# A change to a kernel

A Trainium2 kernel in raw Bass. Each change is traced through the code before it is run; then its result is given, and at the end why.

## The reference

~~~python
import numpy as np
import jax
import jax.numpy as jnp
def _softmax(x, axis=-1):
    return jax.nn.softmax(x, axis=axis)
def _gelu(x):
    return jax.nn.gelu(x, approximate=True)
def _silu(x):
    return jax.nn.silu(x)
def _sigmoid(x):
    return jax.nn.sigmoid(x)
def _layernorm(x, axis=-1, eps=1e-05):
    m = jnp.mean(x, axis=axis, keepdims=True)
    v = jnp.var(x, axis=axis, keepdims=True)
    return (x - m) / jnp.sqrt(v + eps)
def _scatter_add(tgt, idx, src, axis=0):
    return tgt.at[idx].add(src)
def _segment_sum(src, seg, n):
    return jax.ops.segment_sum(src, seg, n)
kernel_name = 'mk_adj_resnorm_d1_adj_r2_415a81'
def setup_inputs(seed: int=0):
    np.random.seed(seed)
    _w = jnp.asarray
    def _rec_inputs():
        import jax
        import jax.numpy as jnp
        _gk = jax.random.key(seed)
        x = 0.0002279 + 0.9999 * jax.random.normal(jax.random.fold_in(_gk, 1), (4096, 128), jnp.float32)
        _a = jax.random.bernoulli(jax.random.fold_in(_gk, 2), 0.00195312, (4096, 4096))
        _a = jnp.logical_or(_a, jnp.swapaxes(_a, -1, -2))
        _a = jnp.logical_or(_a, jnp.eye(4096, dtype=bool))
        adj = _a.astype(jnp.int32)
        return (x, adj)
    x, adj = _rec_inputs()
    def _L0_gnn_setup():
        import jax, jax.numpy as jnp
        import numpy as np
        N, D = (4096, 128)
        key = jax.random.key(seed)
        k1, k2, k3 = jax.random.split(key, 3)
        adj = jax.random.randint(k1, (N, N), 0, 2, dtype=jnp.int32)
        emb = jax.random.normal(k2, (N, D), dtype=jnp.float32)
        attn = jax.random.normal(k3, (2 * D, 1), dtype=jnp.float32)
        return {'adj': adj, 'emb': emb, 'attn': attn}
    _L0_gnn_all = _L0_gnn_setup()
    _L0_gnn_in = {k: v for k, v in _L0_gnn_all.items() if k in ('attn',)}
    del _L0_gnn_all
    return {'x': x, 'adj': adj, 'L0_gnn_attn': _L0_gnn_in['attn']}
def reference(x, adj, L0_gnn_attn):
    import jax
    import jax.numpy as jnp
    def _L0_gnn_ref(adj, emb, attn):
        import jax, jax.numpy as jnp
        import numpy as np
        N, D = (4096, 128)
        d = emb.shape[1]
        s_i = emb @ attn[:d]
        s_j = emb @ attn[d:]
        e = jax.nn.leaky_relu(s_i + s_j.T, negative_slope=0.2)
        neg_inf = jnp.float32(-1000000000.0)
        e = e + jnp.where(adj > 0, jnp.float32(0.0), neg_inf)
        alpha = jax.nn.softmax(e, axis=1)
        return alpha @ emb
    x = _layernorm(x + _L0_gnn_ref(adj, x, L0_gnn_attn), axis=-1)
    return x
_drawn_inputs = setup_inputs
def setup_inputs(seed=0):
    import zlib
    import numpy as np
    out = dict(_drawn_inputs(seed))
    spreads = {}
    factors = {}
    for name, (base, spread) in spreads.items():
        noise = np.random.default_rng([zlib.crc32(name.encode()), seed]).standard_normal(out[name].shape)
        drawn = base * np.exp(spread * noise) if base else spread * noise
        out[name] = jnp.asarray(drawn.astype(out[name].dtype))
    for name, factor in factors.items():
        out[name] = (out[name] * factor).astype(out[name].dtype)
    return out
~~~

## The kernel

This version passes the check below.

~~~python
import concourse.bass as bass
from concourse import mybir
from contextlib import ExitStack
def gat_kernel(nc: bass.Bass, x: bass.AP, adj: bass.AP, attn: bass.AP, out: bass.AP):
    fp32 = mybir.dt.float32
    i32 = mybir.dt.int32
    u8 = mybir.dt.uint8
    u32 = mybir.dt.uint32
    ALU = mybir.AluOpType
    ACT = mybir.ActivationFunctionType
    X = mybir.AxisListType.X
    P = 128
    N, D = x.shape
    DEN = D - 1
    Q = 4
    B = 32
    K = 4
    F = N // (Q * B * K)
    QC = N // Q
    TILES = N // P
    CHUNKS = TILES
    T = 8
    STRIPES = 4
    SC = CHUNKS // STRIPES
    LOW_HALF = (0, 1)
    HIGH_HALF = (2, 3)
    BLOCKS = TILES // K
    PIECES = 4
    PC = CHUNKS // PIECES
    PF = F // PIECES
    ALL_PIECES = BLOCKS * PIECES
    RUN = QC // PIECES
    ADJ_SLOTS = 5
    PROD_SLOT = 3
    XT_SLOT = 4
    BYTE_SLOTS = 3
    MASK_SLOTS = 6
    W_SLOTS = 12
    BY_DVE = 1
    SECOND_HALF_AT = 3
    HALVED = (0, 1, 2, 3, 4)
    TURN_AT = 5
    FIRST_TURN_AT = PC - 1
    TURN_BACK_AT = 6
    RESIDUAL_AT = 19
    TAKE_SUMS_AT = [4, 9, 13, 18, 22, 27, 31]
    SUM_ROWS_IN = 3
    NORMALISE_IN = 4
    LAST = 8
    FINAL_GROUPS = [slice(0, 2), slice(2, 3), slice(3, 4)]
    EARLY = len(FINAL_GROUPS) - 2
    FINAL = TILES - K
    NORM_GROUPS = FINAL // K
    S_J_BY_ACT = 2
    SLOPE = 0.2
    EPS = 1e-5
    NEG_INF = -1e9
    LEAST = 1e-37
    MOST = 1e28
    BANK = 512
    RB = N // BANK
    XT_BANK = 4
    MAX_BANK = 4
    WARM_BANK = 2
    ATTN_J_BANK = 0
    ATTN_I_BANK = 1
    S_I_BANK = [3, 2, 1, 0, 5, 6, 7, 4]
    SUM_BANK = [3, 2]
    BACK_BANK = [1, 0]
    X_CUTS = [0, SC, 2 * SC, CHUNKS]
    X_PARTS = len(X_CUTS) - 1
    IN_FLIGHT = 3
    WARM = 14
    adj_v = adj.rearrange("(r f b k) (q u c) -> f u q b k r c", r=Q, f=F, b=B, k=K, q=Q, u=PIECES)
    x_v = x.rearrange("(q f b k) d -> q b f (k d)", q=Q, f=F, b=B, k=K)
    out_v = out.rearrange("(q f b k) d -> f q b (k d)", q=Q, f=F, b=B, k=K)
    xi_v = x.rearrange("(t p) d -> p t d", p=P)
    with ExitStack() as ctx:
        def sb(name, shape, dt):
            return ctx.enter_context(nc.sbuf_tensor(name, shape, dt))
        def sem(name):
            return ctx.enter_context(nc.semaphore(name))
        adj_in = sb("adj_in", [P, ADJ_SLOTS, K, Q, RUN], i32)
        mask_bytes = sb("mask_bytes", [P, BYTE_SLOTS, K, Q, RUN], u8)
        mask_t = sb("mask_t", [P, MASK_SLOTS, PF, K * P, K], u8)
        weights = sb("weights", [P, W_SLOTS, K * P], fp32)
        x_raw = sb("x_raw", [P, CHUNKS, D], fp32)
        xj = sb("xj", [P, CHUNKS, D], fp32)
        sums = sb("sums", [P, K * P], fp32)
        neg_last = sb("neg_last", [P, CHUNKS], fp32)
        last_x = sb("last_x", [P, CHUNKS], fp32)
        q_row = sb("q_row", [P, N], fp32)
        unused = sb("unused", [P, K, D], fp32)
        attn_row_in = sb("attn_row_in", [1, 2 * D], fp32)
        attn_iw = sb("attn_iw", [P, P], fp32)
        attn_j = sb("attn_j", [P, D], fp32)
        ident = sb("ident", [P, P], fp32)
        ones = sb("ones", [P, P], fp32)
        s_j = sb("s_j", [P, CHUNKS], fp32)
        below_max = sb("below_max", [P, CHUNKS], fp32)
        r_j = sb("r_j", [P, CHUNKS], fp32)
        d_j = sb("d_j", [P, CHUNKS], fp32)
        smax = sb("smax", [P, 3], fp32)
        rden = sb("rden", [P, T], fp32)
        total = sb("total", [P, T], fp32)
        neg_mean = sb("neg_mean", [P, T], fp32)
        square_sum = sb("square_sum", [P, T], fp32)
        variance = sb("variance", [P, T], fp32)
        half = sb("half", [P, T], fp32)
        rstd = sb("rstd", [P, T], fp32)
        half_moments = sb("half_moments", [P, T, 6], fp32)
        moments = sb("moments", [P, T, 2], fp32)
        deviations = sb("deviations", [P, T], fp32)
        offset = sb("offset", [P, T], fp32)
        eps = sb("eps", [P, 1], fp32)
        worst = sb("worst", [P, T + 2], fp32)
        again = sb("again", [1, 1], i32)
        rows = adj_in[:, :, :, :, :].rearrange("p s k r c -> p s (k r c)")
        adj_rows = rows[:, 0, :]
        scores = rows[:, 1, :].bitcast(fp32)
        leaky = rows[:, 2, :].bitcast(fp32)
        turned = rows[:, 3, :].bitcast(fp32)
        spare = rows[:, 4, :].bitcast(fp32)
        prod = rows[:, PROD_SLOT, :].bitcast(fp32).rearrange("p (c d) -> p c d", d=D)
        xT = rows[:, XT_SLOT, :].bitcast(fp32)
        y = spare[:, 0:2 * D].rearrange("p (s d) -> p s d", d=D)
        attn_row = spare[:, 2 * D:3 * D]
        s_i = spare[:, 3 * D:3 * D + TILES]
        attn_col = spare[:, 4 * D:4 * D + 1]
        neg_max = spare[:, 4 * D + 2:4 * D + 4]
        den = spare[:, 4 * D + 4:4 * D + 6]
        deviation = spare[:, 4 * D + 6:4 * D + 8]
        probs = turned[:, 0:BANK]
        probs_t = turned[:, BANK:2 * BANK]
        x_staged = scores[:, 0:BANK]
        s_j_row = q_row
        xi = x_raw
        psum = ctx.enter_context(nc.psum_tensor("psum", [P, 8, BANK], fp32))
        banks = [psum[:, i, :] for i in range(8)]
        x_loaded = [sem(f"x_loaded{part}") for part in range(X_PARTS)]
        attn_loaded = sem("attn_loaded")
        adj_loaded = [sem(f"adj_loaded{i}") for i in range(ADJ_SLOTS)]
        stored = sem("stored")
        ident_zeroed = sem("ident_zeroed")
        consts_ready = sem("consts_ready")
        ones_ready = sem("ones_ready")
        attn_j_in_psum = sem("attn_j_in_psum")
        attn_i_in_psum = sem("attn_i_in_psum")
        attn_j_ready = sem("attn_j_ready")
        attn_wide = sem("attn_wide")
        xT_in_psum = sem("xT_in_psum")
        xT_ready = sem("xT_ready")
        s_i_in_psum = sem("s_i_in_psum")
        products_ready = sem("products_ready")
        s_j_ready = sem("s_j_ready")
        s_j_by_act_ready = sem("s_j_by_act_ready")
        first_bytes_ready = sem("first_bytes_ready")
        half_bytes_ready = sem("half_bytes_ready")
        act_half_ready = sem("act_half_ready")
        half_mask_ready = sem("half_mask_ready")
        row_max_ready = sem("row_max_ready")
        max_spread = sem("max_spread")
        max_found = sem("max_found")
        below_max_ready = sem("below_max_ready")
        max_scaled = sem("max_scaled")
        factors_ready = sem("factors_ready")
        neg_last_ready = sem("neg_last_ready")
        last_x_ready = sem("last_x_ready")
        q_ready = sem("q_ready")
        xj_scaled = sem("xj_scaled")
        bytes_ready = sem("bytes_ready")
        mask_ready = sem("mask_ready")
        weights_ready = sem("weights_ready")
        weights_used = sem("weights_used")
        tile_summed = sem("tile_summed")
        sums_ready = sem("sums_ready")
        turned_back = sem("turned_back")
        den_ready = sem("den_ready")
        rden_ready = sem("rden_ready")
        y_ready = sem("y_ready")
        total_ready = sem("total_ready")
        mean_ready = sem("mean_ready")
        squares_ready = sem("squares_ready")
        half_moments_ready = sem("half_moments_ready")
        moments_ready = sem("moments_ready")
        last_deviation_ready = sem("last_deviation_ready")
        last_rstd_ready = sem("last_rstd_ready")
        early_out_ready = sem("early_out_ready")
        last_out_ready = sem("last_out_ready")
        early_stored = sem("early_stored")
        last_stored = sem("last_stored")
        variance_ready = sem("variance_ready")
        rstd_ready = sem("rstd_ready")
        offset_ready = sem("offset_ready")
        out_ready = sem("out_ready")
        worst_ready = sem("worst_ready")
        worst_turned = sem("worst_turned")
        worst_found = sem("worst_found")
        again_ready = sem("again_ready")
        inputs_again = sem("inputs_again")
        wide_again = sem("wide_again")
        x_turned = sem("x_turned")
        x_turned_ready = sem("x_turned_ready")
        s_j_in_psum = sem("s_j_in_psum")
        s_j_row_ready = sem("s_j_row_ready")
        s_i_products = sem("s_i_products")
        adj_rows_free = sem("adj_rows_free")
        adj_rows_loaded = sem("adj_rows_loaded")
        score_step = sem("score_step")
        scores_ready = sem("scores_ready")
        probs_ready = sem("probs_ready")
        probs_turned = sem("probs_turned")
        turned_ready = sem("turned_ready")
        staged = sem("staged")
        sum_ready = sem("sum_ready")
        row_step = sem("row_step")
        mean_again = sem("mean_again")
        squares_again = sem("squares_again")
        deviation_ready = sem("deviation_ready")
        scale_ready = sem("scale_ready")
        row_out_ready = sem("row_out_ready")
        row_stored = sem("row_stored")
        def tile(t):
            return x_raw[:, t, :]
        def load_x(queue, quadrants, part):
            first, stop = X_CUTS[part], X_CUTS[part + 1]
            for q in quadrants:
                queue.dma_start(x_raw[B * q:B * (q + 1), first:stop, :].rearrange("b (f k) d -> b f (k d)", k=K),
                                x_v[q, :, first // K:stop // K, :]).then_inc(x_loaded[part], 16)
        def load_piece(queue, quadrants, g):
            if g >= IN_FLIGHT:
                landed = g - IN_FLIGHT
                queue.wait_ge(adj_loaded[landed % ADJ_SLOTS], 16 * Q * (landed // ADJ_SLOTS + 1))
            if g == PROD_SLOT:
                queue.wait_ge(row_max_ready, 1)
            elif g == XT_SLOT:
                queue.wait_ge(s_i_in_psum, RB)
            elif ADJ_SLOTS <= g < ADJ_SLOTS + BY_DVE:
                queue.wait_ge(half_bytes_ready, 1)
                queue.wait_ge(first_bytes_ready, g - ADJ_SLOTS + 1)
            elif g >= ADJ_SLOTS + BY_DVE:
                queue.wait_ge(bytes_ready, g - ADJ_SLOTS - BY_DVE + 1)
            for q in quadrants:
                queue.dma_start(adj_in[B * q:B * (q + 1), g % ADJ_SLOTS, :, :, :],
                                adj_v[g // PIECES, g % PIECES, q, :, :, :, :]).then_inc(adj_loaded[g % ADJ_SLOTS], 16)
        def store_last(queue, g, q, done):
            v = FINAL_GROUPS[g]
            f, k = (FINAL + v.start) // K, v.start % K
            n = v.stop - v.start
            queue.dma_start(out_v[f, q, :, k * D:(k + n) * D],
                            x_raw[B * q:B * (q + 1), FINAL + v.start:FINAL + v.stop, :].rearrange("b k d -> b (k d)")
                            ).then_inc(done, 16)
        def slot_of(n, c):
            return (n * CHUNKS + c) % W_SLOTS
        block = ctx.enter_context(nc.Block())
        @block.sync
        def _(sp):
            sp.dma_start(attn_row_in[:], attn[:, :].rearrange("d o -> o d")).then_inc(attn_loaded, 16)
            for part in range(X_PARTS):
                load_x(sp, LOW_HALF, part)
            for g in range(ALL_PIECES):
                load_piece(sp, LOW_HALF, g)
            for g in range(EARLY):
                sp.wait_ge(early_out_ready, g + 1)
                for q in LOW_HALF:
                    store_last(sp, g, q, last_stored)
            for g in range(EARLY, len(FINAL_GROUPS)):
                sp.wait_ge(last_out_ready, g - EARLY + 1)
                for q in LOW_HALF:
                    store_last(sp, g, q, last_stored)
            sp.wait_ge(again_ready, 1)
            with sp.If(sp.value_load(again[0:1, 0:1], min_val=0, max_val=1) > 0):
                sp.wait_ge(stored, 16 * Q * NORM_GROUPS)
                sp.wait_ge(early_stored, 16 * len(HIGH_HALF) * EARLY)
                sp.wait_ge(last_stored, 16 * (Q * len(FINAL_GROUPS) - len(HIGH_HALF) * EARLY))
                sp.dma_start(xi[:], xi_v).then_inc(inputs_again, 16)
                sp.dma_start(attn_col, attn[D:2 * D, :]).then_inc(inputs_again, 16)
                sp.dma_start(attn_row, attn[0:D, :].rearrange("d o -> o d").broadcast_to([P, D])).then_inc(inputs_again, 16)
                with sp.Fori(0, TILES) as t:
                    sp.wait_ge(adj_rows_free, t + 1)
                    sp.dma_start(adj_rows, adj[bass.ds(t * P, P), :]).then_inc(adj_rows_loaded, 16)
            sp.wait_ge(early_stored, 16 * len(HIGH_HALF) * EARLY)
            sp.wait_ge(last_stored, 16 * (Q * len(FINAL_GROUPS) - len(HIGH_HALF) * EARLY))
        @block.gpsimd
        def _(pool):
            nc.gpsimd.memset(ident[:], 0.0).then_inc(ident_zeroed, 1)
            pool.wait_ge(ident_zeroed, 1)
            nc.gpsimd.affine_select(out=ident[:], in_=ident[:], compare_op=ALU.not_equal, fill=1.0, base=0,
                                    pattern=[[-1, P]], channel_multiplier=1).then_inc(consts_ready, 1)
            nc.gpsimd.memset(half[:], -0.5)
            nc.gpsimd.memset(eps[:], EPS)
            nc.gpsimd.memset(rden[:], 0.0)
            nc.gpsimd.memset(worst[:], 0.0).then_inc(worst_ready, 1)
            pool.wait_ge(products_ready, STRIPES)
            nc.gpsimd.tensor_scalar(neg_last[:], x_raw[:, :, DEN], -1.0, 0.0, ALU.mult, ALU.add).then_inc(neg_last_ready, 1)
            pool.wait_ge(neg_last_ready, 1)
            pool.wait_ge(factors_ready, 1)
            nc.gpsimd.tensor_tensor(last_x[:], neg_last[:], d_j[:], ALU.mult).then_inc(last_x_ready, 1)
            for g in range(NORM_GROUPS):
                pool.wait_ge(total_ready, g + 1)
                nc.gpsimd.tensor_scalar(neg_mean[:, 0:K], total[:, 0:K], -1.0 / D, 0.0, ALU.mult, ALU.add).then_inc(mean_ready, 1)
                pool.wait_ge(squares_ready, g + 1)
                nc.gpsimd.tensor_scalar(variance[:, 0:K], square_sum[:, 0:K], 1.0 / D, EPS, ALU.mult, ALU.add).then_inc(variance_ready, 1)
                pool.wait_ge(variance_ready, g + 1)
                nc.gpsimd.tensor_tensor(rstd[:, 0:K], variance[:, 0:K], half[:, 0:K], ALU.pow).then_inc(rstd_ready, 1)
                pool.wait_ge(rstd_ready, g + 1)
                nc.gpsimd.tensor_tensor(offset[:, 0:K], neg_mean[:, 0:K], rstd[:, 0:K], ALU.mult).then_inc(offset_ready, 1)
                pool.wait_ge(out_ready, g + 1)
                for q in range(Q):
                    pool.dma_start(out_v[g, q, :, :],
                                   x_raw[B * q:B * (q + 1), g * K:(g + 1) * K, :].rearrange("b k d -> b (k d)")).then_inc(stored, 16)
            for g, v in enumerate(FINAL_GROUPS[:EARLY]):
                pool.wait_ge(moments_ready, v.stop)
                nc.gpsimd.tensor_scalar(variance[:, v], moments[:, v, 1], 1.0, EPS,
                                        ALU.mult, ALU.add)
                nc.gpsimd.tensor_scalar(neg_mean[:, v], moments[:, v, 0], -1.0, 0.0,
                                        ALU.mult, ALU.add).then_inc(variance_ready, 1)
                pool.wait_ge(variance_ready, NORM_GROUPS + g + 1)
                nc.gpsimd.tensor_tensor(rstd[:, v], variance[:, v], half[:, v], ALU.pow).then_inc(rstd_ready, 1)
                pool.wait_ge(rstd_ready, NORM_GROUPS + g + 1)
                nc.gpsimd.tensor_tensor(offset[:, v], neg_mean[:, v], rstd[:, v], ALU.mult).then_inc(offset_ready, 1)
            for g in range(EARLY):
                pool.wait_ge(early_out_ready, g + 1)
                for q in HIGH_HALF:
                    store_last(pool, g, q, early_stored)
        @block.scalar
        def _(act):
            for part in range(X_PARTS):
                load_x(act, HIGH_HALF, part)
            load_piece(act, HIGH_HALF, 0)
            for m in range(RB):
                act.wait_ge(xT_in_psum, m + 1)
                nc.scalar.copy(xT[:, m * BANK:(m + 1) * BANK], banks[XT_BANK + m % 4][:, :]).then_inc(xT_ready, 1)
                if m == 0:
                    load_piece(act, HIGH_HALF[0:1], 1)
                if m == 2:
                    load_piece(act, HIGH_HALF[1:2], 1)
                if m == 4:
                    act.wait_ge(products_ready, S_J_BY_ACT + 1)
                    for c in range(S_J_BY_ACT * SC, (S_J_BY_ACT + 1) * SC):
                        last = nc.scalar.activation(prod[:, c, :], prod[:, c, :], ACT.Identity, accum_out=s_j[:, c:c + 1])
                    last.then_inc(s_j_by_act_ready, 1)
                    load_piece(act, HIGH_HALF[0:1], 2)
            load_piece(act, HIGH_HALF[1:2], 2)
            act.wait_ge(below_max_ready, 1)
            nc.scalar.activation(d_j[:], below_max[:], ACT.Exp, scale=SLOPE).then_inc(factors_ready, 1)
            nc.scalar.activation(r_j[:], below_max[:], ACT.Exp, scale=1 - SLOPE)
            nc.scalar.activation(xj[:, :, DEN], below_max[:], ACT.Exp, scale=SLOPE)
            def q_piece(rb):
                act.wait_ge(s_i_in_psum, rb + 1)
                nc.scalar.activation(q_row[:, rb * BANK:(rb + 1) * BANK], banks[S_I_BANK[rb]][:, :], ACT.Exp,
                                     bias=smax[:, 2:3], scale=SLOPE - 1).then_inc(q_ready, 1)
            def scale_xj(first, stop):
                for c in range(first, stop):
                    nc.scalar.activation(xj[:, c, 0:DEN], x_raw[:, c, 0:DEN], ACT.Identity, bias=last_x[:, c:c + 1],
                                         scale=d_j[:, c:c + 1]).then_inc(xj_scaled, 1)
            def bytes_may_go(g):
                act.wait_ge(adj_loaded[g % ADJ_SLOTS], 16 * Q * (g // ADJ_SLOTS + 1))
                if g >= BYTE_SLOTS:
                    act.wait_ge(mask_ready, g - BYTE_SLOTS + 1)
            def half_to_bytes(g, f):
                part = slice(f * P, (f + 1) * P)
                half_bytes = nc.scalar.activation(mask_bytes[:, g % BYTE_SLOTS, :, :, part],
                                                  adj_in[:, g % ADJ_SLOTS, :, :, part], ACT.Sign)
                half_bytes.then_inc(first_bytes_ready if g < BY_DVE else act_half_ready if f == 0 else bytes_ready, 1)
            def to_bytes(g):
                nc.scalar.activation(mask_bytes[:, g % BYTE_SLOTS, :, :, :], adj_in[:, g % ADJ_SLOTS, :, :, :],
                                     ACT.Sign).then_inc(bytes_ready, 1)
            def take_sums(n):
                act.wait_ge(weights_used, (n + 1) * CHUNKS)
                if n > 0:
                    act.wait_ge(turned_back, n)
                nc.scalar.copy(sums[:], banks[SUM_BANK[n % 2]][:, :]).then_inc(sums_ready, 1)
            def sum_rows(g):
                act.wait_ge(y_ready, g * K + K)
                for k in range(K):
                    last = nc.scalar.activation(tile(g * K + k), tile(g * K + k), ACT.Identity, accum_out=total[:, k:k + 1])
                last.then_inc(total_ready, 1)
            def sum_squares(g):
                act.wait_ge(mean_ready, g + 1)
                for k in range(K):
                    last = nc.scalar.activation(unused[:, k, :], tile(g * K + k), ACT.Square, bias=neg_mean[:, k:k + 1],
                                                accum_out=square_sum[:, k:k + 1])
                last.then_inc(squares_ready, 1)
            def normalise(g):
                act.wait_ge(offset_ready, g + 1)
                for k in range(K):
                    last = nc.scalar.activation(tile(g * K + k), tile(g * K + k), ACT.Identity, bias=offset[:, k:k + 1],
                                                scale=rstd[:, k:k + 1])
                last.then_inc(out_ready, 1)
            act.wait_ge(worst_ready, 1)
            act.wait_ge(max_scaled, 1)
            q_piece(0)
            act.wait_ge(last_x_ready, 1)
            scale_xj(0, 1)
            load_piece(act, HIGH_HALF[0:1], 3)
            scale_xj(1, 3)
            act.wait_ge(adj_loaded[0], 16 * Q)
            half_to_bytes(0, 1)
            scale_xj(3, PC)
            load_piece(act, HIGH_HALF[1:2], 3)
            for g in range(BY_DVE, ALL_PIECES):
                bytes_may_go(g)
                if g in HALVED:
                    half_to_bytes(g, 0)
                    if g > BY_DVE:
                        load_piece(act, HIGH_HALF[1:2], g + 2)
                    if g < PIECES:
                        scale_xj(g * PC, g * PC + K)
                    half_to_bytes(g, 1)
                    load_piece(act, HIGH_HALF[0:1], g + 3)
                    if g < PIECES:
                        scale_xj(g * PC + K, g * PC + PC)
                else:
                    to_bytes(g)
                    if g + 2 < ALL_PIECES:
                        load_piece(act, HIGH_HALF[1:2], g + 2)
                    if g + 3 < ALL_PIECES:
                        load_piece(act, HIGH_HALF[0:1], g + 3)
                if g == PIECES - 1:
                    q_piece(1)
                elif g >= PIECES and 2 * (g - PIECES) + 2 < RB:
                    q_piece(2 * (g - PIECES) + 2)
                    q_piece(2 * (g - PIECES) + 3)
                if g - SUM_ROWS_IN in TAKE_SUMS_AT:
                    sum_rows(TAKE_SUMS_AT.index(g - SUM_ROWS_IN))
                    sum_squares(TAKE_SUMS_AT.index(g - SUM_ROWS_IN))
                if g - NORMALISE_IN in TAKE_SUMS_AT:
                    normalise(TAKE_SUMS_AT.index(g - NORMALISE_IN))
                if g in TAKE_SUMS_AT:
                    take_sums(TAKE_SUMS_AT.index(g))
            sum_rows(NORM_GROUPS - 1)
            sum_squares(NORM_GROUPS - 1)
            normalise(NORM_GROUPS - 1)
            act.wait_ge(consts_ready, 1)
            nc.scalar.activation(deviations[:, 0:1], eps[:], ACT.Sqrt).then_inc(last_deviation_ready, 1)
            act.wait_ge(last_deviation_ready, 1)
            def last_normalise(g):
                v = FINAL_GROUPS[g]
                act.wait_ge(offset_ready, NORM_GROUPS + g + 1)
                for t in range(v.start, v.stop):
                    last = nc.scalar.activation(tile(FINAL + t), tile(FINAL + t), ACT.Identity,
                                                bias=offset[:, t:t + 1], scale=rstd[:, t:t + 1])
                last.then_inc(early_out_ready, 1)
            def last_deviations(g):
                v = FINAL_GROUPS[g]
                act.wait_ge(moments_ready, v.stop)
                nc.scalar.activation(deviations[:, v], moments[:, v, 1], ACT.Sqrt, bias=eps[:]).then_inc(last_deviation_ready, 1)
            for g in range(EARLY - 1):
                last_normalise(g)
            last_deviations(EARLY)
            last_normalise(EARLY - 1)
            last_deviations(EARLY + 1)
            for g in range(EARLY, len(FINAL_GROUPS)):
                act.wait_ge(last_out_ready, g - EARLY + 1)
                for q in HIGH_HALF:
                    store_last(act, g, q, last_stored)
            act.wait_ge(stored, 16 * Q * NORM_GROUPS)
            act.wait_ge(again_ready, 1)
            with act.If(act.value_load(again[0:1, 0:1], min_val=0, max_val=1) > 0):
                act.wait_ge(inputs_again, 48)
                with act.Fori(0, TILES // 4) as m:
                    nc.scalar.copy(x_staged.rearrange("p (c d) -> p c d", d=D), xi[:, bass.ds(m * 4, 4), :]).then_inc(staged, 1)
                    act.wait_ge(x_turned, m + 1)
                    nc.scalar.copy(turned[:, bass.ds(m * BANK, BANK)], banks[0][:, :]).then_inc(x_turned_ready, 1)
                with act.Fori(0, RB) as rb:
                    act.wait_ge(s_j_in_psum, rb + 1)
                    nc.scalar.copy(s_j_row[:, bass.ds(rb * BANK, BANK)], banks[0][:, :]).then_inc(s_j_row_ready, 1)
                with act.Fori(0, TILES) as t:
                    act.wait_ge(scores_ready, t + 1)
                    nc.scalar.activation(scores, scores, ACT.Exp, bias=neg_max[:, 1:2],
                                         accum_out=den[:, 0:1]).then_inc(probs_ready, 1)
                    act.wait_ge(probs_ready, t + 1)
                    with act.Fori(0, CHUNKS // 4) as m:
                        nc.scalar.copy(probs, scores[:, bass.ds(m * BANK, BANK)]).then_inc(staged, 1)
                        act.wait_ge(probs_turned, t * (CHUNKS // 4) + m + 1)
                        nc.scalar.copy(probs_t, banks[0][:, :]).then_inc(turned_ready, 1)
                    act.wait_ge(mean_again, t + 1)
                    nc.scalar.activation(unused[:, 0, :], y[:, 0, :], ACT.Square, bias=neg_mean[:, 0:1],
                                         accum_out=square_sum[:, 0:1]).then_inc(squares_again, 1)
                    act.wait_ge(squares_again, t + 1)
                    nc.scalar.activation(deviation[:, 0:1], square_sum[:, 0:1], ACT.Sqrt, bias=eps[:],
                                         scale=1.0 / D).then_inc(deviation_ready, 1)
                    act.wait_ge(scale_ready, t + 1)
                    nc.scalar.activation(y[:, 1, :], y[:, 0, :], ACT.Identity, bias=offset[:, 0:1],
                                         scale=deviation[:, 1:2]).then_inc(row_out_ready, 1)
                    act.wait_ge(row_out_ready, t + 1)
                    act.dma_start(out[bass.ds(t * P, P), :], y[:, 1, :]).then_inc(row_stored, 16)
                    act.wait_ge(row_stored, 16 * t + 16)
        @block.vector
        def _(dve):
            def sum_products(st):
                c = slice(st * SC, (st + 1) * SC)
                dve.wait_ge(products_ready, st + 1)
                nc.vector.reduce_sum(s_j[:, c], prod[:, c, :], X).then_inc(s_j_ready, 1)
            def product_of(st):
                c = slice(st * SC, (st + 1) * SC)
                nc.vector.tensor_tensor(prod[:, c, :], x_raw[:, c, :], attn_j[:].unsqueeze(1).broadcast_to([P, SC, D]),
                                        ALU.mult).then_inc(products_ready, 1)
            nc.vector.memset(ones[:], 1.0).then_inc(ones_ready, 1)
            dve.wait_ge(attn_j_in_psum, 1)
            nc.vector.tensor_copy(attn_j[:], banks[ATTN_J_BANK][:, 0:D]).then_inc(attn_j_ready, 1)
            dve.wait_ge(attn_i_in_psum, 1)
            nc.vector.tensor_copy(attn_iw[:], banks[ATTN_I_BANK][:, 0:P]).then_inc(attn_wide, 1)
            dve.wait_ge(attn_j_ready, 1)
            dve.wait_ge(x_loaded[0], 16 * Q)
            product_of(0)
            sum_products(0)
            dve.wait_ge(x_loaded[1], 16 * Q)
            product_of(1)
            sum_products(1)
            dve.wait_ge(x_loaded[2], 16 * Q)
            product_of(2)
            product_of(3)
            sum_products(3)
            dve.wait_ge(s_j_ready, STRIPES - 1)
            dve.wait_ge(s_j_by_act_ready, 1)
            nc.vector.reduce_max(smax[:, 0:1], s_j[:], X).then_inc(row_max_ready, 1)
            dve.wait_ge(max_spread, 1)
            nc.vector.reduce_max(smax[:, 1:2], banks[MAX_BANK][:, 0:P], X).then_inc(max_found, 1)
            dve.wait_ge(max_found, 1)
            nc.vector.tensor_scalar(below_max[:], s_j[:], smax[:, 1:2], None, ALU.subtract).then_inc(below_max_ready, 1)
            nc.vector.tensor_scalar(smax[:, 2:3], smax[:, 1:2], SLOPE - 1, None, ALU.mult).then_inc(max_scaled, 1)
            def turn(g):
                if g >= MASK_SLOTS:
                    dve.wait_ge(weights_ready, (g - MASK_SLOTS + 1) * PC)
                if g < BY_DVE:
                    dve.wait_ge(first_bytes_ready, g + 1)
                else:
                    dve.wait_ge(bytes_ready, g - BY_DVE + 1)
                src = mask_bytes[:, g % BYTE_SLOTS, :, :, :].bitcast(u32).rearrange("p k r (f w) -> p (k r) f w", w=B)
                dst = mask_t[:, g % MASK_SLOTS, :, :, :].rearrange("p f i k -> p f (i k)").bitcast(u32)
                nc.vector.transpose(dst.rearrange("p f (r a) -> p r f a", a=B), src).then_inc(mask_ready, 1)
            def first_to_bytes(g):
                dve.wait_ge(adj_loaded[g], 16 * Q)
                nc.vector.tensor_scalar(mask_bytes[:, g, :, :, :], adj_in[:, g, :, :, :], 0.0, None,
                                        ALU.is_gt).then_inc(first_bytes_ready, 1)
            def turn_half(g, f):
                part = slice(f * P, (f + 1) * P)
                src = mask_bytes[:, g % BYTE_SLOTS, :, :, part].bitcast(u32).rearrange("p k r w -> p (k r) w")
                dst = mask_t[:, g % MASK_SLOTS, f, :, :].rearrange("p i k -> p (i k)").bitcast(u32)
                nc.vector.transpose(dst.rearrange("p (r a) -> p r a", a=B), src).then_inc(mask_ready if f else half_mask_ready, 1)
            def first_half():
                part = slice(0, P)
                nc.vector.tensor_scalar(mask_bytes[:, 0, :, :, part], adj_in[:, 0, :, :, part], 0.0, None,
                                        ALU.is_gt).then_inc(half_bytes_ready, 1)
                dve.wait_ge(half_bytes_ready, 1)
                turn_half(0, 0)
            dve.wait_ge(adj_loaded[0], 16 * Q)
            first_half()
            def group_of(n):
                return FINAL_GROUPS if n == BLOCKS - 1 else [slice(0, K)]
            def sums_of(n, t):
                if n == BLOCKS - 1:
                    return banks[(n * K + t) % 8][:, 0:P]
                return banks[BACK_BANK[n % 2]][:, t * P:(t + 1) * P]
            def denominators(n, g):
                v = group_of(n)[g]
                if n < BLOCKS - 1:
                    dve.wait_ge(turned_back, n + 1)
                    den = banks[BACK_BANK[n % 2]].rearrange("p (t d) -> p t d", d=P)[:, :, DEN]
                else:
                    if v.stop < K:
                        dve.wait_ge(tile_summed, v.stop)
                    else:
                        dve.wait_ge(weights_used, (n + 1) * CHUNKS)
                    bank = (n * K + v.start) % 8
                    den = psum[:, bank:bank + v.stop - v.start, DEN]
                nc.vector.tensor_scalar(rden[:, v], den, LEAST, None, ALU.max).then_inc(den_ready, 1)
            def invert(n, g):
                v = group_of(n)[g]
                dve.wait_ge(den_ready, n + g + 1)
                nc.vector.reciprocal(rden[:, v], rden[:, v]).then_inc(rden_ready, 1)
            def add_x(n, g):
                v = group_of(n)[g]
                dve.wait_ge(rden_ready, n + g + 1)
                for t in range(v.start, v.stop):
                    features = tile(n * K + t)[:, 0:DEN]
                    nc.vector.scalar_tensor_tensor(features, sums_of(n, t)[:, 0:DEN], rden[:, t:t + 1],
                                                   features, ALU.mult, ALU.add).then_inc(y_ready, 1)
            def largest_inverse(n):
                dve.wait_ge(rden_ready, n + len(group_of(n)))
                dve.wait_ge(worst_ready, n + 1)
                nc.vector.tensor_tensor(worst[:, 0:T], worst[:, 0:T], rden[:], ALU.max).then_inc(worst_ready, 1)
            def residual(n):
                dve.wait_ge(worst_ready, 1)
                for g in range(len(group_of(n))):
                    denominators(n, g)
                    invert(n, g)
                    add_x(n, g)
                largest_inverse(n)
            def mean_and_variance(g):
                tiles = range(FINAL_GROUPS[g].start, FINAL_GROUPS[g].stop)
                for t in tiles:
                    dve.wait_ge(y_ready, FINAL + t + 1)
                    nc.vector.bn_stats(half_moments[:, t, :], tile(FINAL + t)).then_inc(half_moments_ready, 1)
                for t in tiles:
                    dve.wait_ge(half_moments_ready, t + 1)
                    nc.vector.bn_aggr(moments[:, t, :], half_moments[:, t, :]).then_inc(moments_ready, 1)
            def last_normalise(g):
                v = FINAL_GROUPS[g]
                dve.wait_ge(last_deviation_ready, g - EARLY + 2)
                nc.vector.reciprocal(rstd[:, v], deviations[:, v]).then_inc(last_rstd_ready, 1)
                dve.wait_ge(last_rstd_ready, g - EARLY + 1)
                for t in range(v.start, v.stop):
                    last = nc.vector.tensor_scalar(tile(FINAL + t), tile(FINAL + t), moments[:, t, 0:1], rstd[:, t:t + 1],
                                                   ALU.subtract, ALU.mult)
                last.then_inc(last_out_ready, 1)
            def final_residual(n):
                for g in range(len(FINAL_GROUPS) + 1):
                    if g < len(FINAL_GROUPS):
                        denominators(n, g)
                        invert(n, g)
                        add_x(n, g)
                        mean_and_variance(g)
                    else:
                        largest_inverse(n)
                        dve.wait_ge(worst_ready, n + 2)
                        nc.vector.reduce_max(worst[:, T:T + 1], worst[:, 0:T], X).then_inc(worst_found, 1)
                    if g > EARLY:
                        last_normalise(g - 1)
            def weigh(n, c):
                if n * CHUNKS + c >= W_SLOTS:
                    dve.wait_ge(weights_used, n * CHUNKS + c - W_SLOTS + 1)
                nc.vector.scalar_tensor_tensor(
                    weights[:, slot_of(n, c), :], q_row[:, n * BANK:(n + 1) * BANK], r_j[:, c:c + 1],
                    mask_t[:, (n * PIECES + c // PC) % MASK_SLOTS, c // K % PF, :, c % K],
                    ALU.max, ALU.min).then_inc(weights_ready, 1)
            for n in range(BLOCKS):
                dve.wait_ge(q_ready, n + 1)
                for c in range(CHUNKS):
                    g = n * PIECES + c // PC
                    if c % PC == 0 and g in HALVED:
                        dve.wait_ge(half_mask_ready, HALVED.index(g) + 1)
                    elif c % PC == 0 or c % PC == K and g in HALVED:
                        dve.wait_ge(mask_ready, g + 1)
                    weigh(n, c)
                    if n > 0 and c == RESIDUAL_AT:
                        residual(n - 1)
                    if c % PC == SECOND_HALF_AT and g in HALVED:
                        if g == 0:
                            dve.wait_ge(first_bytes_ready, 1)
                            turn_half(0, 1)
                        else:
                            dve.wait_ge(bytes_ready, g - BY_DVE + 1)
                            turn_half(g, 1)
                    if c % PC == (FIRST_TURN_AT if g == 0 else TURN_AT) and g + 1 < ALL_PIECES:
                        if g + 1 < BY_DVE:
                            first_to_bytes(g + 1)
                        if g + 1 in HALVED:
                            dve.wait_ge(act_half_ready, HALVED.index(g + 1))
                            turn_half(g + 1, 0)
                        else:
                            turn(g + 1)
            final_residual(BLOCKS - 1)
            dve.wait_ge(worst_turned, 1)
            nc.vector.reduce_max(worst[0:1, T + 1:T + 2], banks[0][0:1, 0:P], X).then_inc(worst_found, 1)
            dve.wait_ge(worst_found, 2)
            nc.vector.tensor_scalar(again[:], worst[0:1, T + 1:T + 2], MOST, None, ALU.is_gt).then_inc(again_ready, 1)
            dve.wait_ge(again_ready, 1)
            with dve.If(dve.value_load(again[0:1, 0:1], min_val=0, max_val=1) > 0):
                dve.wait_ge(inputs_again, 48)
                nc.vector.tensor_scalar(attn_iw[:], ones[:], attn_col, None, ALU.mult).then_inc(wide_again, 1)
                nc.vector.tensor_tensor(leaky.rearrange("p (t d) -> p t d", t=TILES), xi[:],
                                        attn_row.unsqueeze(1).broadcast_to([P, TILES, D]),
                                        ALU.mult).then_inc(s_i_products, 1)
                dve.wait_ge(s_i_products, 1)
                nc.vector.reduce_sum(s_i, leaky.rearrange("p (t d) -> p t d", t=TILES), X).then_inc(adj_rows_free, 1)
                dve.wait_ge(adj_rows_free, 1)
                dve.wait_ge(s_j_row_ready, RB)
                with dve.Fori(0, TILES) as t:
                    nc.vector.tensor_scalar(scores, s_j_row[:], s_i[:, bass.ds(t, 1)], None, ALU.add).then_inc(score_step, 1)
                    dve.wait_ge(score_step, t * 4 + 1)
                    nc.vector.scalar_tensor_tensor(leaky, scores, SLOPE, scores, ALU.mult, ALU.max).then_inc(score_step, 1)
                    dve.wait_ge(score_step, t * 4 + 2)
                    dve.wait_ge(adj_rows_loaded, 16 * t + 16)
                    nc.vector.tensor_scalar(scores, adj_rows, 0.0, NEG_INF, ALU.is_le, ALU.mult).then_inc(adj_rows_free, 1)
                    dve.wait_ge(adj_rows_free, t + 2)
                    nc.vector.tensor_tensor(scores, scores, leaky, ALU.add).then_inc(score_step, 1)
                    dve.wait_ge(score_step, t * 4 + 3)
                    nc.vector.reduce_max(neg_max[:, 0:1], scores, X).then_inc(score_step, 1)
                    dve.wait_ge(score_step, t * 4 + 4)
                    nc.vector.tensor_scalar(neg_max[:, 1:2], neg_max[:, 0:1], -1.0, None, ALU.mult).then_inc(scores_ready, 1)
                    dve.wait_ge(sum_ready, t + 1)
                    nc.vector.reciprocal(den[:, 1:2], den[:, 0:1]).then_inc(row_step, 1)
                    dve.wait_ge(row_step, t * 4 + 1)
                    nc.vector.scalar_tensor_tensor(y[:, 0, :], banks[4][:, 0:D], den[:, 1:2],
                                                   xi[:, bass.ds(t, 1), :].rearrange("p o d -> p (o d)"),
                                                   ALU.mult, ALU.add).then_inc(row_step, 1)
                    dve.wait_ge(row_step, t * 4 + 2)
                    nc.vector.reduce_sum(total[:, 0:1], y[:, 0, :], X).then_inc(row_step, 1)
                    dve.wait_ge(row_step, t * 4 + 3)
                    nc.vector.tensor_scalar(neg_mean[:, 0:1], total[:, 0:1], -1.0 / D, None, ALU.mult).then_inc(mean_again, 1)
                    dve.wait_ge(deviation_ready, t + 1)
                    nc.vector.reciprocal(deviation[:, 1:2], deviation[:, 0:1]).then_inc(row_step, 1)
                    dve.wait_ge(row_step, t * 4 + 4)
                    nc.vector.tensor_tensor(offset[:, 0:1], neg_mean[:, 0:1], deviation[:, 1:2],
                                            ALU.mult).then_inc(scale_ready, 1)
                    dve.wait_ge(row_stored, 16 * t + 16)
        @block.tensor
        def _(pe):
            pe.wait_ge(consts_ready, 1)
            for _ in range(WARM):
                nc.tensor.transpose(banks[WARM_BANK][:, 0:P], ident[:], ident[:])
            pe.wait_ge(ones_ready, 1)
            pe.wait_ge(attn_loaded, 16)
            nc.tensor.matmul(banks[ATTN_J_BANK][:, 0:D], ones[0:1, :], attn_row_in[:, D:2 * D],
                             start=True, stop=True).then_inc(attn_j_in_psum, 1)
            nc.tensor.matmul(banks[ATTN_I_BANK][:, 0:P], attn_row_in[:, 0:D], ones[0:1, :],
                             start=True, stop=True).then_inc(attn_i_in_psum, 1)
            def turn_x(m):
                if m * K in X_CUTS:
                    pe.wait_ge(x_loaded[X_CUTS.index(m * K)], 16 * Q)
                if m >= 4:
                    pe.wait_ge(xT_ready, m - 3)
                for k in range(K):
                    last = nc.tensor.transpose(banks[XT_BANK + m % 4][:, k * P:(k + 1) * P], x_raw[:, m * K + k, :], ident[:])
                last.then_inc(xT_in_psum, 1)
            def s_i_piece(rb):
                pe.wait_ge(attn_wide, 1)
                bank = S_I_BANK[rb]
                pe.wait_ge(xT_ready, max(rb + 1, bank + 1 if bank >= XT_BANK else 0))
                if bank == MAX_BANK:
                    pe.wait_ge(max_found, 1)
                nc.tensor.matmul(banks[bank][:, :], attn_iw[:], xT[:, rb * BANK:(rb + 1) * BANK],
                                 start=True, stop=True).then_inc(s_i_in_psum, 1)
            for m in range(4):
                turn_x(m)
            s_i_piece(0)
            s_i_piece(1)
            turn_x(4)
            turn_x(5)
            s_i_piece(2)
            turn_x(6)
            turn_x(7)
            pe.wait_ge(attn_j_ready, 1)
            s_i_piece(3)
            pe.wait_ge(row_max_ready, 1)
            pe.wait_ge(xT_ready, MAX_BANK + 1)
            nc.tensor.matmul(banks[MAX_BANK][:, 0:P], smax[:, 0:1].broadcast_to([P, P]), ident[:],
                             start=True, stop=True).then_inc(max_spread, 1)
            for rb in range(4, RB):
                s_i_piece(rb)
            def turn_back(n):
                pe.wait_ge(sums_ready, n + 1)
                if n < 2:
                    pe.wait_ge(q_ready, S_I_BANK.index(BACK_BANK[n]) + 1)
                else:
                    pe.wait_ge(y_ready, (n - 1) * K)
                for t in range(K):
                    last = nc.tensor.transpose(banks[BACK_BANK[n % 2]][:, t * P:(t + 1) * P], sums[:, t * P:(t + 1) * P], ident[:])
                last.then_inc(turned_back, 1)
            def block_product(n, c):
                nc.tensor.matmul(banks[SUM_BANK[n % 2]][:, :], xj[:, c, :], weights[:, slot_of(n, c), :],
                                 start=(c == 0), stop=(c == CHUNKS - 1)).then_inc(weights_used, 1)
            def product(c, t):
                return nc.tensor.matmul(banks[((BLOCKS - 1) * K + t) % 8][:, 0:D], weights[:, slot_of(BLOCKS - 1, c), t * P:(t + 1) * P],
                                        xj[:, c, :], start=(c == 0), stop=(c == CHUNKS - 1))
            for n in range(BLOCKS):
                last_chunks = LAST if n == BLOCKS - 1 else 0
                for c in range(CHUNKS - last_chunks):
                    if n == 0:
                        pe.wait_ge(xj_scaled, c + 1)
                    pe.wait_ge(weights_ready, n * CHUNKS + c + 1)
                    if c == 0:
                        if n < 2:
                            pe.wait_ge(q_ready, S_I_BANK.index(SUM_BANK[n]) + 1)
                        elif n < BLOCKS - 1:
                            pe.wait_ge(sums_ready, n - 1)
                        else:
                            pe.wait_ge(q_ready, RB)
                    if n < BLOCKS - 1:
                        block_product(n, c)
                    else:
                        for t in range(K):
                            last = product(c, t)
                        last.then_inc(weights_used, 1)
                    if n > 0 and c == TURN_BACK_AT:
                        turn_back(n - 1)
            for t in range(K):
                for c in range(CHUNKS - LAST, CHUNKS):
                    if t == 0:
                        pe.wait_ge(weights_ready, (BLOCKS - 1) * CHUNKS + c + 1)
                    last = product(c, t)
                    if t == K - 1:
                        last.then_inc(weights_used, 1)
                if t < K - 1:
                    last.then_inc(tile_summed, 1)
            pe.wait_ge(worst_found, 1)
            nc.tensor.transpose(banks[0][0:1, 0:P], worst[:, T:T + 1], ident[:]).then_inc(worst_turned, 1)
            pe.wait_ge(again_ready, 1)
            with pe.If(pe.value_load(again[0:1, 0:1], min_val=0, max_val=1) > 0):
                def turn_staged(source, done):
                    for k in range(4):
                        last = nc.tensor.transpose(banks[0][:, k * P:(k + 1) * P], source[:, k * P:(k + 1) * P], ident[:])
                    last.then_inc(done, 1)
                with pe.Fori(0, TILES // 4) as m:
                    pe.wait_ge(staged, m + 1)
                    turn_staged(x_staged, x_turned)
                pe.wait_ge(x_turned_ready, TILES // 4)
                pe.wait_ge(wide_again, 1)
                def s_j_piece(rb):
                    nc.tensor.matmul(banks[0][:, :], attn_iw[:], turned[:, bass.ds(rb * BANK, BANK)],
                                     start=True, stop=True).then_inc(s_j_in_psum, 1)
                s_j_piece(0)
                with pe.Fori(1, RB) as rb:
                    pe.wait_ge(s_j_row_ready, rb)
                    s_j_piece(rb)
                pe.wait_ge(s_j_row_ready, RB)
                def products(m, start=False, stop=False):
                    for k in range(4):
                        last = nc.tensor.matmul(banks[4][:, 0:D], probs_t[:, k * P:(k + 1) * P],
                                                xi[:, bass.ds(m * 4 + k, 1), :].rearrange("p o d -> p (o d)"),
                                                start=start and k == 0, stop=stop and k == 3)
                    return last
                M = CHUNKS // 4
                with pe.Fori(0, TILES) as t:
                    pe.wait_ge(staged, t * M + M + 1)
                    turn_staged(probs, probs_turned)
                    pe.wait_ge(turned_ready, t * M + 1)
                    products(0, start=True)
                    with pe.Fori(1, M - 1) as m:
                        pe.wait_ge(staged, t * M + m + M + 1)
                        turn_staged(probs, probs_turned)
                        pe.wait_ge(turned_ready, t * M + m + 1)
                        products(m)
                    pe.wait_ge(staged, t * M + M + M)
                    turn_staged(probs, probs_turned)
                    pe.wait_ge(turned_ready, t * M + M)
                    products(M - 1, stop=True).then_inc(sum_ready, 1)
_INS = ['x', 'adj', 'L0_gnn_attn']
def kernel(**inputs):
    import numpy as _np
    import concourse.bacc as _bacc
    from concourse import mybir as _mybir
    from concourse.bass_utils import run_bass_kernel_spmd as _run
    nc = _bacc.Bacc("TRN2", target_bir_lowering=False, num_devices=1)
    arrays, args = {}, []
    for name in _INS:
        a = _np.ascontiguousarray(inputs[name])
        arrays[f"in_{name}_dram"] = a
        args.append(nc.dram_tensor(f"in_{name}_dram", a.shape, _mybir.dt.from_np(a.dtype), kind="ExternalInput").ap())
    args.append(nc.dram_tensor("out_0_dram", (4096, 128), _mybir.dt.float32, kind="ExternalOutput").ap())
    gat_kernel(nc, *args)
    r = _run(nc, [arrays], core_ids=[0])
    return r.results[0]["out_0_dram"]
~~~

## The check

Each version is built for the chip and then run in the instruction-level simulator with its race detector on. The run must end, and the outputs must be finite and agree with the reference within bounds. A version can fail by a data race, a semaphore race, a deadlock, NaN or inf, wrong values, a read of memory that it has not written, or a refusal by the build. The simulator fills memory that was never written with NaN and refuses most reads of bytes that still belong to an earlier tile. The race detector takes semaphore waits and drains, with what follows from them, as order. Queue order serves between TensorE's matmuls and transposes, except in the row-tile case below; on another engine it does not order a compute instruction's write after an earlier compute instruction's read, whatever the distance. It also counts as data races, when nothing orders them, two engines on one PSUM bank and 32-partition quadrant, reads included; two matmuls from different row tiles of one tiling mode into one bank and quadrant; and two Pool instructions in which different Q7 cores both read or both write the same 16 partitions, the cores being counted from each operand's start partition. A wait on an engine's compute instruction covers its earlier compute instructions. Most reads of SBUF or PSUM bytes last written under another tensor's name are refused, padding included.

## Change 1, to the kernel above

~~~diff
--- before.py
+++ after.py
@@ -69,6 +69,7 @@
     BACK_BANK = [1, 0]
     X_CUTS = [0, SC, 2 * SC, CHUNKS]
     X_PARTS = len(X_CUTS) - 1
+    LOADS = [(stop - first) // K for first, stop in zip(X_CUTS, X_CUTS[1:])]
     IN_FLIGHT = 3
     WARM = 14
     adj_v = adj.rearrange("(r f b k) (q u c) -> f u q b k r c", r=Q, f=F, b=B, k=K, q=Q, u=PIECES)
@@ -225,8 +226,9 @@
         def load_x(queue, quadrants, part):
             first, stop = X_CUTS[part], X_CUTS[part + 1]
             for q in quadrants:
-                queue.dma_start(x_raw[B * q:B * (q + 1), first:stop, :].rearrange("b (f k) d -> b f (k d)", k=K),
-                                x_v[q, :, first // K:stop // K, :]).then_inc(x_loaded[part], 16)
+                for f in range(first // K, stop // K):
+                    queue.dma_start(x_raw[B * q:B * (q + 1), f * K:(f + 1) * K, :].rearrange("b k d -> b (k d)"),
+                                    x_v[q, :, f, :]).then_inc(x_loaded[part], 16)
         def load_piece(queue, quadrants, g):
             if g >= IN_FLIGHT:
                 landed = g - IN_FLIGHT
@@ -503,13 +505,13 @@
             dve.wait_ge(attn_i_in_psum, 1)
             nc.vector.tensor_copy(attn_iw[:], banks[ATTN_I_BANK][:, 0:P]).then_inc(attn_wide, 1)
             dve.wait_ge(attn_j_ready, 1)
-            dve.wait_ge(x_loaded[0], 16 * Q)
+            dve.wait_ge(x_loaded[0], 16 * Q * LOADS[0])
             product_of(0)
             sum_products(0)
-            dve.wait_ge(x_loaded[1], 16 * Q)
+            dve.wait_ge(x_loaded[1], 16 * Q * LOADS[1])
             product_of(1)
             sum_products(1)
-            dve.wait_ge(x_loaded[2], 16 * Q)
+            dve.wait_ge(x_loaded[2], 16 * Q * LOADS[2])
             product_of(2)
             product_of(3)
             sum_products(3)
@@ -710,7 +712,7 @@
                              start=True, stop=True).then_inc(attn_i_in_psum, 1)
             def turn_x(m):
                 if m * K in X_CUTS:
-                    pe.wait_ge(x_loaded[X_CUTS.index(m * K)], 16 * Q)
+                    pe.wait_ge(x_loaded[X_CUTS.index(m * K)], 16 * Q * LOADS[X_CUTS.index(m * K)])
                 if m >= 4:
                     pe.wait_ge(xT_ready, m - 3)
                 for k in range(K):
~~~

### Trace

1. The hunks, in order.
 - Hunk 1 adds the Python list `LOADS`, built from `X_CUTS` and `K`.
 - Hunk 2 changes `load_x`: each quadrant's single DMA over `first:stop` becomes one DMA per group `f` of K chunks. It touches `x_raw`, `x_v`, `x_loaded[part]`, and the SP and ACT queues.
 - Hunk 3 changes the three Vector waits on `x_loaded[0..2]` from `16 * Q` to `16 * Q * LOADS[i]`.
 - Hunk 4 changes the PE wait in `turn_x` in the same way.

2. Constants. N=4096, D=128, P=128, Q=4, B=32, K=4, so F = 4096/(4·32·4) = 8. TILES = CHUNKS = 32 and SC = 32/4 = 8. `X_CUTS = [0, SC, 2 * SC, CHUNKS]` is [0, 8, 16, 32], and `X_PARTS` is 3. `LOADS` pairs (0,8), (8,16), (16,32), giving 8/4=2, 8/4=2, 16/4=4, so [2, 2, 4]. All divisions are exact. `K` and `X_CUTS` are assigned above the line. `K` inside the comprehension is a local of `gat_kernel` and resolves. The name `LOADS` is used for nothing else.

3. Shapes of the new DMA. The destination is `x_raw[B * q:B * (q + 1), f * K:(f + 1) * K, :]`, which is [32, 4, 128], rearranged to [32, 512]. Chunks f·4 to f·4+3 are adjacent in the partition's row, so `(k d)` merges into one run of 512 fp32, 2048 bytes. The source `x_v[q, :, f, :]` comes from a view of shape [q=4, b=32, f=8, 512] and yields [32, 512]. The shapes agree, and both are fp32, so no cast is asked of the SP and ACT queues. Partitions appear only in dim 0. The same merged form is used for the stores of `x_raw` groups.

4. Does each byte land where it did before? Row ((q·8+f)·32+b)·4+k of x goes to partition 32q+b, chunk 4f+k. The old DMA split its chunk range as `(f k)` with f from first//K, the same map. First trip: part 0, q=0, f=0 writes partitions 0-31, chunks 0-3. Middle: part 1 has `range(2, 4)`, with f=2 writing chunks 8-11 and f=3 writing 12-15. Last: part 2 has `range(4, 8)`, with f=7 writing chunks 28-31. Together the parts cover chunks 0 to 31 once for each quadrant. No two DMAs overlap, so their lack of mutual order is harmless.

5. Counts. SP calls `load_x(sp, LOW_HALF, part)` for q=0,1 and ACT calls it with `HIGH_HALF` for q=2,3. Part 0: 4 quadrants × 2 loads × 16 = 128, and the wait is 16·4·2 = 128. Part 1 is 128 against 128. Part 2: 4 × 4 × 16 = 256, and the wait is 16·4·4 = 256. Each wait equals everything its semaphore ever receives, so no wait can hang for want of increments.

6. Could a wait be met by a partial mix of increments? In the Trainium skill's page on DMA bandwidth and descriptors, a semaphore shared by DMAs in flight is dangerous at an intermediate value, since early engine completions of one transfer can fill in for another, while the full count means all data landed. Is an intermediate value waited on anywhere? The waits on `x_loaded` are the three Vector ones and the one in `turn_x`; all ask for the total. No later DMA increments these semaphores: the recompute path uses `inputs_again`. Two queues contribute, but any completion order reaches the total only when all are done. That removes the semaphore race.

7. PE indices. `if m * K in X_CUTS` holds for m=0 (0, index 0), m=2 (8, index 1) and m=4 (16, index 2). Would index 3 be looked up, overrunning `LOADS`? That needs m=8, and the calls are `range(4)`, 4, 5, 6, 7, with m=7 giving 28. Not reached. m=0 and 1 read chunks 0-7 after `x_loaded[0]` ≥ 128. m=2 and 3 read chunks 8-15 after `x_loaded[1]` ≥ 128. m=4 waits for 256 on `x_loaded[2]`, and m=5 to 7 read chunks 20-31 behind it on the same queue.

8. Vector reads. `product_of(0)` reads chunks 0-7 after 128. `product_of(1)` reads 8-15 after 128. `product_of(2)` reads 16-23 and `product_of(3)` reads 24-31, both after 256. Each range lies wholly in the parts waited for.

9. Other readers of `x_raw`. Pool's `neg_last` reads `x_raw[:, :, DEN]` after `pool.wait_ge(products_ready, STRIPES)`, reached only after all four Vector products, hence after all three totals. ACT's `scale_xj` follows `act.wait_ge(last_x_ready, 1)`, which follows `neg_last`. In-place writes in `add_x` come later on Vector, after the same waits. For ACT's later writes in `sum_rows`, `y_ready` gives the chain. None reads earlier than the loads cover.

10. Queue neighbours. SP now issues 2·(2+2+4)=16 x loads instead of 6, then the unchanged `load_piece` calls; ACT likewise issues 16. Could this close a cycle? `load_x` has no wait in it, and the following `load_piece(act, HIGH_HALF, 0)` has none at g=0, since `g >= IN_FLIGHT` is false. The issuing sequencers therefore reach the old instructions in the same order. Descriptors: 32 runs of 2 KiB in each DMA, far from the limit of 65,535 per engine. A slowest dim of 32 on both sides lets k be 16, and the full increment is 16 either way.

11. Timing shifts. The added issue time delays ACT's first `xT` copy and the adj loads. Does any access depend on x arriving early? `prod` and `xT` live in adj slots 3 and 4, and reloading those waits on `row_max_ready` and `s_i_in_psum`, both unchanged and count-based. The PSUM handoffs use `xT_ready` and `xT_in_psum`. No order is taken from elapsed time.

12. Space. No tensor or semaphore is added, so SBUF, PSUM and the semaphore count stay put.

13. Weighing. No fault was found in addresses, shapes, counts or index range. The riskiest new access is the read of chunks 16-31 by `product_of(2)`, `product_of(3)` and `turn_x(4)` to `turn_x(7)`, now fed by sixteen DMAs from two queues. It is closed by `dve.wait_ge(x_loaded[2], 16 * Q * LOADS[2])` and its PE twin, both 256, the exact total. The forecast is that the version passes.

Verdict before the run: it passes the check (chance of passing: 96 in 100).

### Result

The version passed the check. It also gave the right result on a Trainium2 chip.

## Why change 1 passed

A near version failed with a semaphore race:

~~~text
SemaphoreRace: PE (I-1913) waits for semaphore $100 x_loaded0 >= 64, which can be met by Activation (I-359) (incremented it to 16), SP (I-53) (incremented it to 32), Activation (I-360) (incremented it to 48), SP (I-54) (incremented it to 64) and also by Activation (I-361) (incremented it to 80), SP (I-55) (incremented it to 96), Activation (I-362) (incremented it to 112), SP (I-56) (incremented it to 128): on hardware the wait may pass after either.
~~~

From that version to this one:

~~~diff
--- before.py
+++ after.py
@@ -70,4 +70,5 @@
     X_CUTS = [0, SC, 2 * SC, CHUNKS]
     X_PARTS = len(X_CUTS) - 1
+    LOADS = [(stop - first) // K for first, stop in zip(X_CUTS, X_CUTS[1:])]
     IN_FLIGHT = 3
     WARM = 14
@@ -505,11 +506,11 @@
             nc.vector.tensor_copy(attn_iw[:], banks[ATTN_I_BANK][:, 0:P]).then_inc(attn_wide, 1)
             dve.wait_ge(attn_j_ready, 1)
-            dve.wait_ge(x_loaded[0], 16 * Q)
+            dve.wait_ge(x_loaded[0], 16 * Q * LOADS[0])
             product_of(0)
             sum_products(0)
-            dve.wait_ge(x_loaded[1], 16 * Q)
+            dve.wait_ge(x_loaded[1], 16 * Q * LOADS[1])
             product_of(1)
             sum_products(1)
-            dve.wait_ge(x_loaded[2], 16 * Q)
+            dve.wait_ge(x_loaded[2], 16 * Q * LOADS[2])
             product_of(2)
             product_of(3)
@@ -712,5 +713,5 @@
             def turn_x(m):
                 if m * K in X_CUTS:
-                    pe.wait_ge(x_loaded[X_CUTS.index(m * K)], 16 * Q)
+                    pe.wait_ge(x_loaded[X_CUTS.index(m * K)], 16 * Q * LOADS[X_CUTS.index(m * K)])
                 if m >= 4:
                     pe.wait_ge(xT_ready, m - 3)
~~~

The change splits each quadrant's load of `x_raw` into `stop // K - first // K` DMAs, all incrementing the same `x_loaded[part]`. The easiest place to break was the thresholds. Part 0 now receives 4 quadrants × 2 loads × 16 = 128, part 1 the same, and part 2 receives 4 × 4 × 16 = 256. The lines that keep it right are `dve.wait_ge(x_loaded[0], 16 * Q * LOADS[0])`, its two siblings, and the scaled wait in `turn_x`. With `LOADS` = [2, 2, 4] each asks for the full total.

The near version kept `16 * Q` = 64. Its message names the PE wait on `x_loaded0 >= 64`, with eight increments running to 128. By issue order, I-53 and I-54 are likely quadrant 0 and I-359 and I-360 quadrant 2, so in that order 64 is reached with quadrants 1 and 3 unloaded. `turn_x(0)` would then transpose stale or unwritten rows. The Vector waits had the same flaw, though the message names only PE.

The deciding rule comes from the message and the Trainium skill's DMA page: an intermediate value of a semaphore shared by DMAs in flight does not tell which bytes have landed; only the full count does.

The trace in hindsight. The forecast was right. Steps 5 and 6 decided it: 128, 128 and 256 increments against waits of 128, 128 and 256, and no wait at an intermediate value. Step 7 kept the `LOADS` index within 0 to 2. Recounting the 16 x loads per queue instead of 6, the 32 runs of 2 KiB per DMA and the sixteen DMAs of part 2 gives the same numbers. The simulator pass settles the doubts about address mapping and index range there, and the separate chip run gave the right result. No step rested on left-out lines.

To carry over. When one DMA is split into several that increment the same semaphore, recount the total and check that every wait on it, on each engine that reads the data, asks for that full total, unless each increment it leaves out is ordered after the wait or after the increments it counts.
